# A change to a kernel

A Trainium2 kernel in Tile for eight cores. Each change is traced through the code before it is run; then its result is given, and at the end why.

## The inputs

From the reference program:

~~~python
kernel_name = 'mk_audio_tower_d1_tok_audfeat512_r4_a30714'
~~~

The reference program's inputs, by name, type and shape, before any split over the cores:

~~~text
x: bfloat16 [64, 375, 128]
L0_tok_W: bfloat16 [128, 2048]
L0_tok_b: bfloat16 [128]
L0_attn_w_qkv: bfloat16 [128, 384]
L0_attn_w_out: bfloat16 [128, 128]
L0_attn_b_out: bfloat16 [128]
L0_ffn_w1: bfloat16 [64, 128, 256]
L0_ffn_b1: bfloat16 [64, 256]
L0_ffn_w2: bfloat16 [64, 256, 128]
L0_ffn_b2: bfloat16 [64, 128]
L0_ffn_router_w: bfloat16 [128, 64]
L0_ffn_router_b: bfloat16 [64]
~~~

## The kernel

This version passes the check below.

~~~python
import numpy as np
import ml_dtypes
from concourse import mybir
BF = mybir.dt.bfloat16
F32 = mybir.dt.float32
AF = mybir.ActivationFunctionType
OP = mybir.AluOpType
AX = mybir.AxisListType
NP = 4
NT = 46
TOK = 368
E = 64
H = 256
D = 128
def input_shard_spec():
    return {"x": (("core_a", "core_b", "hbm"), None, None)}
def _consts():
    bf = ml_dtypes.bfloat16
    ident = np.eye(128, dtype=np.float32)
    kmask = np.zeros((128, 8, NT), np.float32)
    for h in range(8):
        kmask[16 * h:16 * h + 16, h, :] = 0.25
    vmask = np.zeros((128, 34), np.float32)
    vmask[0:46, 0:16] = 1.0
    vmask[46:92, 16:32] = 1.0
    vmask[0:46, 32] = 1.0
    vmask[46:92, 33] = 1.0
    sel = np.eye(128, dtype=np.float32)
    sel[127, :] = -1.0
    sel[:, 127] = 0.0
    allc = np.concatenate([ident, sel, kmask.reshape(128, -1), vmask], axis=1)
    return allc.astype(bf)
def kernel(tc, ins, outs):
    nc = tc.nc
    x, out = ins["x"], outs[0]
    ctab = nc.inline_tensor(_consts(), name="ctab")
    NC_ = 256 + 8 * NT + 34
    NEV = 16
    ET = mybir.EngineType
    GT = 184
    CE = 16
    dcomb = [nc.dram_tensor(f"dcomb{g}", [E, GT], BF) for g in range(2)]
    with tc.sbuf_pool(name="big", bufs=1) as big, tc.sbuf_pool(name="wk", bufs=2) as wk, \
            tc.manual_schedule(engines={ET.PE, ET.Activation, ET.DVE, ET.Pool}):
        cst = big.tile([128, NC_], BF, name="cst")
        ident = cst[:, 0:128]
        sel = cst[:, 128:256]
        kmask = cst[:, 256:256 + 8 * NT]
        vmask = cst[:, 256 + 8 * NT:NC_]
        X = big.tile([96, NP, 8, 128], BF, name="X")
        xT = [big.tile([128, 1032], BF, name=f"xT{j}") for j in range(NP)]
        xTv = [t[:, 0:1024].rearrange("d (r s m) -> d r s m", r=8, s=2) for t in xT]
        xf = x[:, :, :].flatten().rearrange("(r d) -> r d", d=128)
        Wsb = big.tile([128, 2048], BF, name="Wsb")
        wqkv = big.tile([128, 384], BF, name="wqkv")
        wout = big.tile([128, 128], BF, name="wout")
        brow = big.tile([1, 2, 128], BF, name="brow")
        rw = big.tile([128, E], BF, name="rw")
        rbrow = big.tile([1, E], BF, name="rbrow")
        rlast = big.tile([1, E], BF, name="rlast")
        b2sb = big.tile([E, D], BF, name="b2sb")
        w1 = big.tile([128, E, H], BF, name="w1")
        w2 = big.tile([128, E, 2, D], BF, name="w2")
        w1d, w2d, b1d = ins["L0_ffn_w1"], ins["L0_ffn_w2"], ins["L0_ffn_b1"]
        def xrows(b, n):
            return xf[375 * b:375 * b + n, :].rearrange("(m r) d -> m (r d)", r=8)
        def load_x1(s, j):
            nc.sync.dma_start(out=X[48 * s:48 * s + 48, j].rearrange("m r d -> m (r d)"), in_=xrows(2 * j + s, 384))
        wz = big.tile([128, 512], BF, name="wz")
        nc.vector.memset(wz[:], 0.0)
        nc.vector.memset(X[64:96, 3, :, :], 0.0)
        nc.scalar.dma_start(out=cst[:, 0:128], in_=ctab[:, 0:128])
        nc.scalar.dma_start(out=Wsb[:, 0:1024], in_=ins["L0_tok_W"][:, 0:1024])
        nc.scalar.dma_start(out=Wsb[:, 1024:2048], in_=ins["L0_tok_W"][:, 1024:2048])
        nc.scalar.dma_start(out=cst[:, 128:NC_], in_=ctab[:, 128:NC_])
        for j in range(3):
            load_x1(0, j)
            load_x1(1, j)
        load_x1(0, 3)
        nc.sync.dma_start(out=X[48:80, 3].rearrange("m r d -> m (r d)"), in_=xrows(7, 256))
        nc.sync.dma_start(out=X[80:94, 3].rearrange("m r d -> m (r d)"),
                          in_=xf[2625 + 256:2625 + 368, :].rearrange("(m r) d -> m (r d)", r=8))
        nc.sync.dma_start(out=X[94:95, 3, 0:7].rearrange("m r d -> m (r d)"),
                          in_=xf[2625 + 368:3000, :].rearrange("(m r) d -> m (r d)", r=7))
        nc.gpsimd.dma_start(out=brow[:, 0], in_=ins["L0_tok_b"][:].unsqueeze(0))
        nc.gpsimd.dma_start(out=brow[:, 1], in_=ins["L0_attn_b_out"][:].unsqueeze(0))
        nc.gpsimd.dma_start(out=rlast[:], in_=ins["L0_ffn_router_w"][127:128, :])
        nc.gpsimd.dma_start(out=rbrow[:], in_=ins["L0_ffn_router_b"][:].unsqueeze(0))
        nc.gpsimd.dma_start(out=wqkv[:], in_=ins["L0_attn_w_qkv"][:, :])
        nc.gpsimd.dma_start(out=rw[:], in_=ins["L0_ffn_router_w"][:, :])
        nc.gpsimd.dma_start(out=wout[:], in_=ins["L0_attn_w_out"][:, :])
        nc.gpsimd.dma_start(out=b2sb[:], in_=ins["L0_ffn_b2"][:, :])
        nc.sync.dma_start(out=w1[127:128, :, :], in_=b1d[:, :].unsqueeze(0))
        lbs = {}
        NS = 5
        def load_w1r(k, eng):
            sl = slice(8 * k, 8 * k + 8)
            eng.dma_start(out=w1[0:112, sl], in_=w1d[sl, 0:112, :].rearrange("e d h -> d e h"))
            eng.dma_start(out=w1[112:127, sl], in_=w1d[sl, 112:127, :].rearrange("e d h -> d e h"))
        def load_lb(k, eng):
            sl = slice(8 * k, 8 * k + 8)
            lb = wk.tile([128, 8, H], BF, name="lb", bufs=4)
            lbs[k] = lb
            if 8 * k < NEV:
                eng.dma_start(out=lb[:], in_=w1d[sl].rearrange("e d h -> d e h"))
            else:
                eng.dma_start(out=lb[:], in_=w1d[sl, 127:128, :].rearrange("e d h -> d e h").to_broadcast([128, 8, H]))
        def load_w1(k, eng):
            if 8 * k >= NEV:
                load_w1r(k, eng)
            load_lb(k, eng)
        def load_w2(k, eng):
            sl = slice(8 * k, 8 * k + 8)
            eng.dma_start(out=w2[:, sl], in_=w2d[sl].rearrange("e (p c) d -> p e c d", c=2))
        for k in range(NS):
            load_w1(k, nc.sync)
            if k == 2:
                for q in range(3):
                    load_w2(q, nc.sync)
            elif k > 2:
                load_w2(k, nc.sync)
        load_w1r(5, nc.sync)
        nc.scalar.preload_act_table_set("natural_log_exp_and_others")
        ones = big.tile([1, 128], BF, name="ones")
        nc.vector.memset(ones[:], 1.0)
        x2 = [big.tile([128, 2, 128], BF, name=f"x2_{g}") for g in range(2)]
        eps = big.tile([128, 1], F32, name="eps")
        nc.vector.memset(eps[:], 1e-5)
        mhalf = big.tile([128, 2], F32, name="mhalf")
        nc.vector.memset(mhalf[:], -0.5)
        for j in range(NP):
            nc.vector.memset(xT[j][:, 0:1024].rearrange("d (a m) -> d a m", m=64)[:, :, 48:64], 0.0)
            nc.vector.memset(xT[j][:, 1024:1032], 0.0)
        for g in range(2):
            nc.vector.memset(x2[g][:, :, 127:128], 1.0)
        Vbd = [big.tile([92, 2, 2, 4, 34], BF, name=f"Vbd{g}") for g in range(2)]
        rwp = big.tile([128, E], BF, name="rwp")
        x2T = [big.tile([128, 2, 2, NT], BF, name=f"x2T{g}") for g in range(2)]
        hb = [big.tile([128, 2, 128], BF, name=f"hb{g}") for g in range(2)]
        WT = big.tile([128, 16, 128], BF, name="WT")
        combT = [big.tile([E, 2, 2 * NT], BF, name=f"combT{g}") for g in range(2)]
        ysb = [big.tile([128, GT], BF, name=f"ysb{g}") for g in range(2)]
        osb = [big.tile([92, 2 * D], BF, name=f"osb{g}") for g in range(2)]
        every = [big.tile([92, 8, 2 * D], BF, name=f"every{g}") for g in range(2)]
        nsub = [NEV // 4]
        nev = [0]
        def w1_sub(n=1):
            for _ in range(n):
                i = nsub[0]
                if i >= 16:
                    return
                sl = slice(4 * i, 4 * i + 4)
                nc.gpsimd.tensor_tensor(w1[0:127, sl], w1[0:127, sl], lbs[i // 2][0:127, 4 * (i % 2):4 * (i % 2) + 4],
                                        op=OP.subtract)
                nsub[0] += 1
        with tc.psum_pool(name="ph", bufs=1) as ph:
            hpt = [ph.tile([128, 512], F32, name=f"hps{g}") for g in range(2)]
            hps = [hpt[j // 2][:, 128 * (j % 2):128 * (j % 2) + 128] for j in range(NP)]
            y = hpt[0][:].rearrange("p (g t) -> p g t", g=2)[:, :, 0:GT]
            T = [dict(), dict()]
            wt = [None]
            def warm(n, w=128):
                for _ in range(n):
                    nc.tensor.matmul(wt[0][:, 0:w], wz[:, 0:128], wz[:, 0:w], start=True, stop=True,
                                     skip_group_check=True)
            pools = [None, None]
            def ptile(g, shape, dt=F32):
                return pools[g].tile(shape, dt, name="p", tag="p")
            def stats(g, nm):
                mv = wk.tile([128, 2, 2], F32, name=nm + "v", bufs=2)
                st = wk.tile([128, 2, 6], F32, name=nm + "s", bufs=2)
                for a in range(2):
                    nc.vector.bn_stats(st[:, a], hps[2 * g + a])
                for a in range(2):
                    nc.vector.bn_aggr(mv[:, a], st[:, a])
                T[g]["mv"] = mv
            def rstd(g, nm):
                r1 = wk.tile([128, 2], F32, name=nm + "m", bufs=2)
                nc.scalar.activation(r1[:], T[g]["mv"][:, :, 1], AF.Ln, bias=eps[:])
                r2 = wk.tile([128, 2], F32, name=nm + "e", bufs=2)
                nc.scalar.activation(r2[:], r1[:], AF.Exp, scale=-0.5)
                T[g]["rs"] = r2
            evq = []
            def EVm(n=1):
                for _ in range(n):
                    i = nev[0]
                    if 2 * i >= NEV:
                        return
                    pe = ptile(1, [128, 512])
                    nc.tensor.matmul(pe[:], sel, lbs[i // 4][:, 2 * (i % 4):2 * (i % 4) + 2].rearrange("p e h -> p (e h)"),
                                     start=True, stop=True)
                    evq.append((i, pe))
                    nev[0] += 1
            def EVa(n=1):
                for _ in range(n):
                    if evq:
                        i, pe = evq.pop(0)
                        nc.scalar.copy(w1[0:127, 2 * i:2 * i + 2].rearrange("p e h -> p (e h)"), pe[0:127, :])
            def EV(n=1):
                for _ in range(n):
                    EVm()
                    EVa()
            def rstd_pool(g, nm):
                r1 = wk.tile([128, 2], F32, name=nm + "m", bufs=2)
                nc.gpsimd.tensor_scalar(r1[:], T[g]["mv"][:, :, 1], 1e-5, None, op0=OP.add)
                r2 = wk.tile([128, 2], F32, name=nm + "e", bufs=2)
                nc.gpsimd.tensor_tensor(r2[:], r1[:], mhalf[:], op=OP.pow)
                T[g]["rs"] = r2
            def xpose_w(i):
                pt = ptile(0, [128, 4, 128], BF)
                Wv = Wsb[:].rearrange("e (d p) -> e p d", p=16)
                for q in range(4):
                    nc.tensor.transpose(pt[:, q], Wv[:, 4 * i + q, :], ident[:, :])
                if i % 2 == 1:
                    nc.scalar.copy(WT[:, 4 * i:4 * i + 4], pt[:])
                else:
                    nc.vector.tensor_copy(WT[:, 4 * i:4 * i + 4], pt[:])
            def s_x(j):
                g = j // 2
                pt = ptile(g, [128, 8, 96], BF)
                for r in range(8):
                    nc.tensor.transpose(pt[:, r], X[:, j, r, :], ident[0:96, 0:96])
                pv = pt[:].rearrange("d r (s m) -> d r s m", s=2)
                if j == 0:
                    nc.vector.tensor_copy(xTv[j][:, :, :, 0:48], pv)
                else:
                    nc.scalar.copy(xTv[j][:, :, :, 0:48], pv)
                nc.vector.memset(xTv[j][:, 7, :, 46:47], 0.0)
            def s_patch(j):
                if True:
                    nc.tensor.matmul(hps[j], ones[:], brow[:, 0], start=(j % 2 == 0), stop=False, skip_group_check=True)
                    for p in range(16):
                        o = 128 * (p % 8) + p // 8
                        nc.tensor.matmul(hps[j], xT[j][:, o:o + 128], WT[:, p], start=False, stop=(p == 15),
                                         skip_group_check=True)
            def s_ln1(g):
                stats(g, "a")
            def s_rs1(g):
                rstd(g, "a")
            def s_nb(g):
                nb = wk.tile([128, 1], F32, name="nb", bufs=4)
                nc.vector.scalar_tensor_tensor(nb[:], T[g]["mv"][:, 1, 0:1], -1.0, T[g]["rs"][:, 1:2], op0=OP.mult, op1=OP.mult)
                T[g]["nb"] = nb
            def norm(g, out0, out1, w):
                s_nb(g)
                nc.vector.tensor_scalar(out0, hps[2 * g][:, 0:w], T[g]["mv"][:, 0, 0:1], T[g]["rs"][:, 0:1],
                                        op0=OP.subtract, op1=OP.mult)
                nc.scalar.activation(out1, hps[2 * g + 1][:, 0:w], AF.Identity, scale=T[g]["rs"][:, 1:2], bias=T[g]["nb"][:])
            def s_st(g, a):
                if a == 0:
                    T[g]["mv"] = wk.tile([128, 2, 2], F32, name="av", bufs=2)
                    T[g]["st"] = wk.tile([128, 2, 6], F32, name="as", bufs=2)
                nc.vector.bn_stats(T[g]["st"][:, a], hps[2 * g + a])
            def s_ag(g):
                for a in range(2):
                    nc.vector.bn_aggr(T[g]["mv"][:, a], T[g]["st"][:, a])
            def s_hn(g):
                hn = wk.tile([128, 2, 128], BF, name="hn", bufs=2)
                norm(g, hn[:, 0], hn[:, 1], 128)
                T[g]["hn"] = hn
            def s_hnT(g):
                pt = ptile(g, [128, 2, 128], BF)
                for a in range(2):
                    nc.tensor.transpose(pt[:, a], T[g]["hn"][:, a], ident[:, :])
                hnT = wk.tile([128, 4, 64], BF, name="hnT", bufs=2)
                nc.scalar.copy(hnT[:].rearrange("p s n -> p (s n)"), pt[:].rearrange("p a n -> p (a n)"))
                T[g]["hnT"] = hnT
            def s_qk(g):
                hf = T[g]["hnT"][:].rearrange("p s n -> p (s n)")
                pq = ptile(g, [128, 2, 256])
                nc.tensor.matmul(pq[:, 1], wqkv[:, 128:256], hf, start=True, stop=True)
                nc.tensor.matmul(pq[:, 0], wqkv[:, 0:128], hf, start=True, stop=True)
                kT = wk.tile([128, 4, 64], BF, name="kT", bufs=2)
                nc.scalar.copy(kT[:].rearrange("p s n -> p (s n)"), pq[:, 1])
                qT = wk.tile([128, 4, 64], BF, name="qT", bufs=2)
                nc.scalar.copy(qT[:].rearrange("p s n -> p (s n)"), pq[:, 0])
                T[g].update(kT=kT, qT=qT)
            def s_hnd(g):
                hnd = wk.tile([128, 4, 2, NT], BF, name="hnd", bufs=2)
                nc.vector.tensor_copy(hnd[:], T[g]["hnT"][:, :, 0:NT].unsqueeze(2).to_broadcast([128, 4, 2, NT]))
                T[g]["hnd"] = hnd
            def s_kbd(g, a):
                if a == 0:
                    T[g]["Kbd"] = [None, None]
                Kbd = wk.tile([128, 2, 8, NT], BF, name="Kbd", bufs=4)
                nc.vector.tensor_tensor(
                    Kbd[:],
                    T[g]["kT"][:, 2 * a:2 * a + 2, 0:NT].unsqueeze(2).to_broadcast([128, 2, 8, NT]),
                    kmask.rearrange("p (h k) -> p h k", h=8).unsqueeze(1).to_broadcast([128, 2, 8, NT]), op=OP.mult)
                T[g]["Kbd"][a] = Kbd
            def s_S(g, a):
                ps = ptile(g, [128, 8, NT])
                for s in range(2):
                    nc.tensor.matmul(ps[64 * s:64 * s + 64].rearrange("p h k -> p (h k)"),
                                     T[g]["qT"][:, 2 * a + s], T[g]["Kbd"][a][:, s].rearrange("p h k -> p (h k)"),
                                     start=True, stop=True)
                T[g]["ps", a] = ps
            def s_mx(g, a):
                mx = wk.tile([128, 8], F32, name="mx", bufs=4)
                nc.vector.tensor_reduce(mx[:], T[g]["ps", a][:], op=OP.max, axis=AX.X)
                T[g]["mx", a] = mx
            def s_sub(g, a):
                sx = wk.tile([128, 8, NT], F32, name="sx", bufs=4)
                nc.vector.tensor_tensor(sx[:], T[g]["ps", a][:], T[g]["mx", a][:].unsqueeze(2).to_broadcast([128, 8, NT]),
                                        op=OP.subtract)
                T[g]["sx", a] = sx
            def s_V(g):
                pv = ptile(g, [92, 4, 128])
                for s in range(4):
                    nc.tensor.matmul(pv[:, s], T[g]["hnd"][:, s].rearrange("p a n -> p (a n)"), wqkv[:, 256:384],
                                     start=True, stop=True, skip_group_check=True)
                T[g]["pv"] = pv
            def s_Vm(g):
                pv = T[g]["pv"]
                nc.vector.tensor_tensor(
                    Vbd[g][:, :, :, :, 0:32].rearrange("p a s g c -> p (a s g) c"),
                    pv[:].rearrange("p s (g c) -> p (s g) c", c=32),
                    vmask[0:92, 0:32].unsqueeze(1).to_broadcast([92, 16, 32]), op=OP.mult)
            def s_exp(g, a):
                P = wk.tile([128, 8 * NT], BF, name="P", bufs=4)
                nc.scalar.activation(P[:], T[g]["sx", a][:].rearrange("p h k -> p (h k)"), AF.Exp)
                T[g]["P", a] = P
            def s_PT(g, a, eng):
                if a == 0:
                    T[g]["PT"] = wk.tile([92, 2, 4, 128], BF, name="PT", bufs=2)
                pp = ptile(g, [92, 4, 128], BF)
                for q in range(4):
                    nc.tensor.transpose(pp[:, q], T[g]["P", a][:, 92 * q:92 * q + 92], ident[:, :])
                if eng == "a":
                    nc.scalar.copy(T[g]["PT"][:, a], pp[:])
                else:
                    nc.vector.tensor_copy(T[g]["PT"][:, a], pp[:])
            def s_PV(g):
                po = ptile(g, [128, 2, 4, 34])
                for a in range(2):
                    for s in range(2):
                        for q in range(4):
                            nc.tensor.matmul(po[64 * s:64 * s + 64, a, q], T[g]["PT"][:, a, q, 64 * s:64 * s + 64],
                                             Vbd[g][:, a, s, q], start=True, stop=True, skip_group_check=True)
                ri = wk.tile([128, 8, 2], F32, name="ri", bufs=2)
                pog = po[:].rearrange("p a q c -> p (a q) c")
                nc.vector.reciprocal(ri[:], pog[:, :, 32:34])
                on = wk.tile([128, 2, 128], BF, name="on", bufs=2)
                nc.vector.tensor_tensor(
                    on[:].rearrange("p a (q b c) -> p (a q) b c", q=4, b=2),
                    pog[:, :, 0:32].rearrange("p g (b c) -> p g b c", b=2),
                    ri[:].unsqueeze(3).to_broadcast([128, 8, 2, 16]), op=OP.mult)
                T[g]["on"] = on
            def s_oT(g):
                pt = ptile(g, [128, 2, 128], BF)
                for a in range(2):
                    nc.tensor.transpose(pt[:, a], T[g]["on"][:, a], ident[:, :])
                oT = wk.tile([128, 2, 128], BF, name="oT", bufs=2)
                nc.scalar.copy(oT[:], pt[:])
                T[g]["oT"] = oT
            def s_bo(g):
                for a in range(2):
                    nc.tensor.matmul(hps[2 * g + a], ones[:], brow[:, 1], start=False, stop=False, skip_group_check=True)
            def s_out(g):
                for a in range(2):
                    nc.tensor.matmul(hps[2 * g + a], T[g]["oT"][:, a], wout[:], start=False, stop=True,
                                     skip_group_check=True)
            def s_ln2(g):
                stats(g, "b")
            def s_rs2(g):
                rstd(g, "b")
            def s_x2(g):
                norm(g, x2[g][:, 0, 0:127], x2[g][:, 1, 0:127], 127)
            def s_x2T(g):
                pt = ptile(g, [128, 2, 2, 64], BF)
                for a in range(2):
                    nc.tensor.transpose(pt[:, a].rearrange("p s n -> p (s n)"), x2[g][:, a], ident[:, :])
                nc.vector.tensor_copy(x2T[g][:], pt[:, :, :, 0:NT])
                nc.scalar.copy(hb[g][:], hpt[g][:, 0:256].rearrange("p (a d) -> p a d", a=2))
            def s_logit(g):
                pl = ptile(g, [92, 2, E])
                for a in range(2):
                    nc.tensor.matmul(pl[:, a], x2T[g][:, a].rearrange("p s n -> p (s n)"), rwp[:], start=True, stop=True,
                                     skip_group_check=True)
                nm = wk.tile([92, 2], F32, name="nm", bufs=2)
                nc.vector.tensor_reduce(nm[:], pl[:], op=OP.max, axis=AX.X, negate=True)
                nl = wk.tile([92, 2, E], F32, name="nl", bufs=2)
                nc.vector.tensor_scalar(nl[:], pl[:], -1.0, None, op0=OP.mult)
                T[g].update(nl=nl, pl=pl, nm=nm)
            def s_e1(g):
                e1 = wk.tile([92, 2, E], F32, name="e1", bufs=2)
                sm = wk.tile([92, 2], F32, name="sm", bufs=2)
                for a in range(2):
                    nc.scalar.activation(e1[:, a], T[g]["pl"][:, a], AF.Exp, bias=T[g]["nm"][:, a:a + 1],
                                         accum_out=sm[:, a:a + 1])
                T[g].update(e1=e1, sm=sm)
            def s_th1(g):
                nh = wk.tile([92, 2], F32, name="nh", bufs=1)
                nc.vector.tensor_scalar(nh[:], T[g]["nm"][:], 0.5, None, op0=OP.mult)
                th = wk.tile([92, 2, E], F32, name="th", bufs=2)
                for a in range(2):
                    nc.scalar.activation(th[:, a], T[g]["pl"][:, a], AF.Tanh, bias=nh[:, a:a + 1], scale=0.5)
                T[g]["th"] = th
            def s_th2(g, nm):
                th = T[g]["th"]
                nc.vector.tensor_scalar(th[:], th[:], -1.0, 1.0, op0=OP.mult, op1=OP.add)
                re = wk.tile([92, 2, E], F32, name="re", bufs=2)
                nc.vector.reciprocal(re[:], th[:])
                ex = wk.tile([92, 2, E], F32, name=nm, bufs=2)
                nc.vector.tensor_scalar(ex[:], re[:], 2.0, -1.0, op0=OP.mult, op1=OP.add)
                T[g][nm] = ex
            def s_th3(g):
                sm = wk.tile([92, 2], F32, name="sm", bufs=2)
                nc.vector.tensor_reduce(sm[:], T[g]["e1"][:], op=OP.add, axis=AX.X)
                r1 = wk.tile([92, 2], F32, name="r1", bufs=2)
                nc.vector.reciprocal(r1[:], sm[:])
                nc.vector.tensor_scalar(r1[:], r1[:], 0.5, None, op0=OP.mult)
                r2 = wk.tile([92, 2], F32, name="r2", bufs=2)
                nc.vector.tensor_scalar(r2[:], r1[:], -1.0, None, op0=OP.mult)
                th = wk.tile([92, 2, E], F32, name="th", bufs=2)
                for a in range(2):
                    nc.scalar.activation(th[:, a], T[g]["e1"][:, a], AF.Tanh, scale=r1[:, a:a + 1], bias=r2[:, a:a + 1])
                T[g]["th"] = th
            def s_top(g, rnd):
                nl = T[g]["nl"]
                m8 = wk.tile([92, 2, 8], F32, name="m8", bufs=4)
                for a in range(2):
                    nc.vector.max(m8[:, a], nl[:, a])
                if rnd == 2:
                    nc.vector.memset(m8[:, :, 6:8], 3.0e38)
                for a in range(2):
                    nc.vector.match_replace(nl[:, a], m8[:, a], nl[:, a], -3.0e38)
            def s_top0(g):
                s_top(g, 0)
            def s_r(g):
                r1 = wk.tile([92, 2], F32, name="r1", bufs=2)
                nc.vector.reciprocal(r1[:], T[g]["sm"][:])
                r2 = wk.tile([92, 2], F32, name="r2", bufs=2)
                nc.vector.tensor_scalar(r2[:], r1[:], -1.0, None, op0=OP.mult)
                T[g].update(r1=r1, r2=r2)
            def s_z(g):
                r1, r2 = T[g]["r1"], T[g]["r2"]
                z = wk.tile([92, 2, E], F32, name="z", bufs=2)
                for a in range(2):
                    nc.scalar.activation(z[:, a], T[g]["e1"][:, a], AF.Exp, scale=r1[:, a:a + 1], bias=r2[:, a:a + 1])
                T[g]["z"] = z
            def s_top1(g):
                s_top(g, 1)
            def s_top2(g):
                s_top(g, 2)
            def s_comb(g):
                cw = wk.tile([92, 2, E], F32, name="cw", bufs=2)
                cs = wk.tile([92, 2], F32, name="cs", bufs=2)
                for a in range(2):
                    nc.vector.scalar_tensor_tensor(cw[:, a], T[g]["nl"][:, a], -1.0e38, T[g]["z"][:, a], op0=OP.is_gt,
                                                   op1=OP.mult, accum_out=cs[:, a:a + 1])
                rc = wk.tile([92, 2], F32, name="rc", bufs=2)
                nc.vector.reciprocal(rc[:], cs[:])
                cmb = wk.tile([92, 2, E], BF, name="cmb", bufs=2)
                nc.vector.tensor_tensor(cmb[:], cw[:], rc[:].unsqueeze(2).to_broadcast([92, 2, E]), op=OP.mult)
                T[g]["cmb"] = cmb
            def s_combT(g):
                pc = ptile(1, [E, 2, 92], BF)
                for a in range(2):
                    nc.tensor.transpose(pc[:, a], T[g]["cmb"][:, a], ident[0:92, 0:92])
                nc.vector.tensor_copy(combT[g][:], pc[:])
                nc.sync.dma_start(out=dcomb[g][:, :], in_=combT[g][:].rearrange("e a t -> e (a t)"))
            cbs = {}
            def s_cb(g, lo, hi):
                cb = wk.tile([128, CE, GT], BF, name="cb", bufs=6)
                nc.sync.dma_start(out=cb[:, 0:hi - lo], in_=dcomb[g][lo:hi, :].unsqueeze(0).to_broadcast([128, hi - lo, GT]))
                for e in range(lo, hi):
                    cbs[(g, e)] = (cb, e - lo)
            def s_y0(g):
                yg = y[:, g]
                nc.tensor.matmul(yg, b2sb[:], combT[g][:].rearrange("e a t -> e (a t)"), start=(g == 0), stop=False,
                                 skip_group_check=True)
                iv = ident.rearrange("p (s n) -> p s n", s=2)[:, :, 0:NT]
                for a in range(2):
                    nc.tensor.matmul(y[:, g, 92 * a:92 * a + 92], hb[g][:, a], iv, start=False, stop=False,
                                     skip_group_check=True)
            stages = [s_patch, s_ln1, s_rs1, s_hn, s_hnT, s_qk, s_kbd, s_S, s_V, s_exp, s_PT, s_PV, s_oT, s_out,
                      s_ln2, s_rs2, s_x2, s_x2T, s_logit, s_top0, s_z, s_top1, s_top2, s_comb]
            with tc.psum_pool(name="pB", bufs=2) as pB:
                pools[1] = pB
                with tc.psum_pool(name="pA", bufs=3) as pA, tc.psum_pool(name="pW", bufs=1) as pW:
                    wt[0] = pW.tile([128, 512], F32, name="wt")
                    pools[0] = pA
                    warm(5, 512)
                    s_x(0)
                    warm(2, 512)
                    s_x(1)
                    warm(2, 512)
                    xpose_w(0)
                    xpose_w(1)
                    xpose_w(2)
                    xpose_w(3)
                    nc.vector.tensor_copy(
                        Vbd[0][:, :, :, :, 32:34].rearrange("p a s g c -> p (a s g) c"),
                        vmask[0:92, 32:34].unsqueeze(1).to_broadcast([92, 16, 2]))
                    nc.vector.tensor_copy(
                        Vbd[1][:, :, :, :, 32:34].rearrange("p a s g c -> p (a s g) c"),
                        vmask[0:92, 32:34].unsqueeze(1).to_broadcast([92, 16, 2]))
                    pr = ptile(0, [128, E])
                    nc.tensor.matmul(pr[:], ones[:], rlast[:], start=True, stop=True)
                    nc.vector.tensor_tensor(rwp[:], rw[:], pr[:], op=OP.subtract)
                    nc.gpsimd.dma_start(out=rwp[127:128, :], in_=rbrow[:])
                    s_x(2)
                    s_x(3)
                    for j in range(NP):
                        s_patch(j)
                    s_ln1(0)
                    s_rs1(0)
                    s_hn(0)
                    s_st(1, 0)
                    s_hnT(0)
                    EVm(2)
                    s_st(1, 1)
                    s_ag(1)
                    s_hnd(0)
                    s_qk(0)
                    s_rs1(1)
                    s_kbd(0, 0)
                    s_kbd(0, 1)
                    warm(3)
                    s_S(0, 0)
                    s_S(0, 1)
                    s_hn(1)
                    EVa(2)
                    s_mx(0, 0)
                    s_V(0)
                    s_hnT(1)
                    s_sub(0, 0)
                    s_mx(0, 1)
                    s_exp(0, 0)
                    s_bo(0)
                    s_qk(1)
                    s_sub(0, 1)
                    s_Vm(0)
                    s_PT(0, 0, "v")
                    s_exp(0, 1)
                    s_PT(0, 1, "v")
                    EV(1)
                    w1_sub(4)
                    s_hnd(1)
                    s_kbd(1, 0)
                    s_PV(0)
                    EV(1)
                    s_kbd(1, 1)
                    s_S(1, 0)
                    s_oT(0)
                    s_mx(1, 0)
                    s_out(0)
                    s_bo(1)
                    EV(1)
                    s_ln2(0)
                    s_rs2(0)
                    s_sub(1, 0)
                    s_S(1, 1)
                    EV(1)
                    s_x2(0)
                    s_mx(1, 1)
                    s_x2T(0)
                    s_exp(1, 0)
                    s_sub(1, 1)
                    s_logit(0)
                    EVm(1)
                    s_e1(0)
                    s_exp(1, 1)
                    s_r(0)
                    s_top0(0)
                    EVa(1)
                    s_z(0)
                    s_top1(0)
                    s_top2(0)
                    s_comb(0)
                    EV(1)
                    w1_sub(2)
                with tc.psum_pool(name="pf", bufs=2) as pf:
                    Bst = [lambda: (s_V(1), s_Vm(1)), lambda: s_PT(1, 0, "a"), lambda: s_PT(1, 1, "v"), lambda: s_PV(1), lambda: s_oT(1),
                           lambda: s_out(1), lambda: (s_ln2(1), rstd_pool(1, "b")), lambda: s_x2(1), lambda: s_x2T(1),
                           lambda: s_logit(1), lambda: (s_th1(1), s_top0(1)), lambda: s_th2(1, "e1"), lambda: s_th3(1),
                           lambda: s_top1(1), lambda: s_th2(1, "z"), lambda: s_top2(1), lambda: s_comb(1), lambda: s_combT(1)]
                    items = [(g, i) for g in range(2) for i in range(E // 2)]
                    NI = len(items)
                    NPE = 4
                    G = {}
                    G2 = {}
                    CP = {}
                    mp = [0]
                    qp = [0]
                    def mult(n):
                        g, i = items[n]
                        if n < NPE:
                            cbe = CP.pop(n)[:]
                        else:
                            cb, o = cbs[(g, 2 * i)]
                            cbe = cb[:, o:o + 2].rearrange("p e t -> p (e t)")
                        g2 = wk.tile([128, 2, 2 * GT], BF, name="g2", bufs=4)
                        nc.vector.tensor_tensor(g2[:], G.pop(n)[:], cbe.unsqueeze(1).to_broadcast([128, 2, 2 * GT]), op=OP.mult)
                        G2[n] = g2
                    def cpm(n):
                        g, i = items[n]
                        cp = ptile(1, [128, 2 * GT])
                        for q in range(2):
                            nc.tensor.matmul(cp[:, GT * q:GT * q + GT], ident[0:E, 2 * i + q:2 * i + q + 1].to_broadcast([E, 128]),
                                             combT[g][:].rearrange("e a t -> e (a t)"), start=True, stop=True,
                                             skip_group_check=True)
                        CP[n] = cp
                    def mm1(n):
                        g, i = items[n]
                        hh = pf.tile([128, 2, 512], F32, name="hh")
                        for q in range(2):
                            for c in range(2):
                                nc.tensor.matmul(hh[:, c, GT * q:GT * q + GT],
                                                 w1[:, 2 * i + q, :].rearrange("d (p c) -> d c p", c=2)[:, c],
                                                 x2T[g][:].rearrange("p a s n -> p (a s n)"), start=True, stop=True,
                                                 skip_group_check=True)
                        gt = wk.tile([128, 2, 2 * GT], BF, name="g", bufs=6)
                        nc.scalar.activation(gt[:], hh[:, :, 0:2 * GT], AF.Gelu)
                        G[n] = gt
                    def mm2(n):
                        g, i = items[n]
                        g2 = G2.pop(n)
                        if i == 0:
                            s_y0(g)
                        for q in range(2):
                            for c in range(2):
                                nc.tensor.matmul(y[:, g], w2[:, 2 * i + q, c], g2[:, c, GT * q:GT * q + GT], start=False,
                                                 stop=(i == E // 2 - 1 and q == 1 and c == 1), skip_group_check=True)
                    def fin1(g):
                        nc.scalar.copy(ysb[g][:], y[:, g])
                    def fin2(g):
                        po = ptile(1, [92, 2, D], BF)
                        for k in range(2):
                            nc.tensor.transpose(po[:, k], ysb[g][:].rearrange("d (i k) -> d k i", k=2)[:, k], ident[:, :])
                        nc.vector.tensor_copy(osb[g][:], po[:].rearrange("p k d -> p (k d)"))
                    def lag(n):
                        return 2
                    for n in range(NI + 8):
                        if n >= 2 and n % 4 != 3 and Bst:
                            Bst.pop(0)()
                        if n < NI:
                            mm1(n)
                        L = lag(n)
                        while mp[0] <= min(n - L, NI - 1):
                            m = mp[0]
                            if m < NPE:
                                cpm(m)
                            mult(m)
                            mp[0] += 1
                        while qp[0] <= min(n - L - 1, NI - 1):
                            mm2(qp[0])
                            if qp[0] == 31:
                                fin1(0)
                            if qp[0] == 33:
                                fin2(0)
                            qp[0] += 1
                        if n == 1:
                            s_combT(0)
                            load_lb(5, nc.sync)
                            s_cb(0, 2 * NPE, 16)
                            s_cb(0, 16, 32)
                            load_w2(5, nc.sync)
                            s_cb(0, 32, 48)
                            load_w1(6, nc.sync)
                            s_cb(0, 48, 56)
                            load_w1(7, nc.sync)
                            load_w2(6, nc.sync)
                            s_cb(0, 56, 64)
                            load_w2(7, nc.sync)
                            w1_sub(2)
                        elif 12 < n < 30 and n % 2 == 0:
                            w1_sub(1)
                        if n > 1 and not Bst and (1, 0) not in cbs:
                            for k in range(4):
                                s_cb(1, CE * k, CE * k + CE)
                        if mp[0] == NI and qp[0] == NI:
                            break
                    fin1(1)
                    fin2(1)
        ov = out[:, :, :].flatten().rearrange("(r g i f) -> g i r f", r=8, g=2, f=2 * D) if len(out.shape) == 3 else \
            out[:, :].flatten().rearrange("(r g i f) -> g i r f", r=8, g=2, f=2 * D)
        with tc.collective(replica_groups=[list(range(8))], shared_outs=[every[0][:], every[1][:]], sems=2) as cc:
            for g in range(2):
                sem = cc.sems[g]
                inc = cc.remote_dma_broadcast_einops(every[g][:], osb[g][:], remote_sem=sem, repeat="R p f -> S p R f")
                cc.wait_inc(sem, inc, acquire=[every[g][:]])
        for g in range(2):
            nc.sync.dma_start(out=ov[g], in_=every[g][:])
~~~

## The check

Each version is built for the chip and then run in the instruction-level simulator with its race detector on. The run must end, and the outputs must be finite and agree with the reference within bounds. A version can fail by a data race, a semaphore race, a deadlock, NaN or inf, wrong values, a read of memory that it has not written, or a refusal by the build. The simulator fills memory that was never written with NaN and refuses most reads of bytes that still belong to an earlier tile. Tile gives a tile its slot at its first write; tiles of one tag take their slots in the order in which the code first writes them, while other ready work may be reordered; a deadlock over slots is found when the kernel is built.

## Change 1, to the kernel above

~~~diff
--- before.py
+++ after.py
@@ -25,17 +25,14 @@
     vmask[46:92, 16:32] = 1.0
     vmask[0:46, 32] = 1.0
     vmask[46:92, 33] = 1.0
-    sel = np.eye(128, dtype=np.float32)
-    sel[127, :] = -1.0
-    sel[:, 127] = 0.0
-    allc = np.concatenate([ident, sel, kmask.reshape(128, -1), vmask], axis=1)
+    allc = np.concatenate([ident, kmask.reshape(128, -1), vmask], axis=1)
     return allc.astype(bf)
 def kernel(tc, ins, outs):
     nc = tc.nc
     x, out = ins["x"], outs[0]
     ctab = nc.inline_tensor(_consts(), name="ctab")
-    NC_ = 256 + 8 * NT + 34
-    NEV = 16
+    NC_ = 128 + 8 * NT + 34
+    NPB = 4
     ET = mybir.EngineType
     GT = 184
     CE = 16
@@ -44,9 +41,8 @@
             tc.manual_schedule(engines={ET.PE, ET.Activation, ET.DVE, ET.Pool}):
         cst = big.tile([128, NC_], BF, name="cst")
         ident = cst[:, 0:128]
-        sel = cst[:, 128:256]
-        kmask = cst[:, 256:256 + 8 * NT]
-        vmask = cst[:, 256 + 8 * NT:NC_]
+        kmask = cst[:, 128:128 + 8 * NT]
+        vmask = cst[:, 128 + 8 * NT:NC_]
         X = big.tile([96, NP, 8, 128], BF, name="X")
         xT = [big.tile([128, 1032], BF, name=f"xT{j}") for j in range(NP)]
         xTv = [t[:, 0:1024].rearrange("d (r s m) -> d r s m", r=8, s=2) for t in xT]
@@ -90,36 +86,33 @@
         nc.gpsimd.dma_start(out=rw[:], in_=ins["L0_ffn_router_w"][:, :])
         nc.gpsimd.dma_start(out=wout[:], in_=ins["L0_attn_w_out"][:, :])
         nc.gpsimd.dma_start(out=b2sb[:], in_=ins["L0_ffn_b2"][:, :])
+        lrow = []
+        for k in range(NPB):
+            lr = wk.tile([1, 8, H], BF, name="lr", tag="cb", bufs=6)
+            nc.scalar.dma_start(out=lr[:], in_=ins["L0_ffn_w1"][8 * k:8 * k + 8, 127:128, :].rearrange("e d h -> d e h"))
+            lrow.append(lr)
         nc.sync.dma_start(out=w1[127:128, :, :], in_=b1d[:, :].unsqueeze(0))
         lbs = {}
-        NS = 5
+        NS = 4
         def load_w1r(k, eng):
             sl = slice(8 * k, 8 * k + 8)
             eng.dma_start(out=w1[0:112, sl], in_=w1d[sl, 0:112, :].rearrange("e d h -> d e h"))
             eng.dma_start(out=w1[112:127, sl], in_=w1d[sl, 112:127, :].rearrange("e d h -> d e h"))
         def load_lb(k, eng):
-            sl = slice(8 * k, 8 * k + 8)
-            lb = wk.tile([128, 8, H], BF, name="lb", bufs=4)
-            lbs[k] = lb
-            if 8 * k < NEV:
-                eng.dma_start(out=lb[:], in_=w1d[sl].rearrange("e d h -> d e h"))
-            else:
-                eng.dma_start(out=lb[:], in_=w1d[sl, 127:128, :].rearrange("e d h -> d e h").to_broadcast([128, 8, H]))
+            lbs[k] = wk.tile([128, 8, H], BF, name="lb", bufs=4)
+            eng.dma_start(out=lbs[k][:], in_=w1d[8 * k:8 * k + 8, 127:128, :].rearrange("e d h -> d e h").to_broadcast([128, 8, H]))
         def load_w1(k, eng):
-            if 8 * k >= NEV:
-                load_w1r(k, eng)
-            load_lb(k, eng)
+            load_w1r(k, eng)
+            if k >= NPB:
+                load_lb(k, eng)
         def load_w2(k, eng):
             sl = slice(8 * k, 8 * k + 8)
             eng.dma_start(out=w2[:, sl], in_=w2d[sl].rearrange("e (p c) d -> p e c d", c=2))
+        for k in range(NPB):
+            lbs[k] = wk.tile([128, 8, H], BF, name="lb", bufs=4)
         for k in range(NS):
             load_w1(k, nc.sync)
-            if k == 2:
-                for q in range(3):
-                    load_w2(q, nc.sync)
-            elif k > 2:
-                load_w2(k, nc.sync)
-        load_w1r(5, nc.sync)
+            load_w2(k, nc.sync)
         nc.scalar.preload_act_table_set("natural_log_exp_and_others")
         ones = big.tile([1, 128], BF, name="ones")
         nc.vector.memset(ones[:], 1.0)
@@ -142,16 +135,16 @@
         ysb = [big.tile([128, GT], BF, name=f"ysb{g}") for g in range(2)]
         osb = [big.tile([92, 2 * D], BF, name=f"osb{g}") for g in range(2)]
         every = [big.tile([92, 8, 2 * D], BF, name=f"every{g}") for g in range(2)]
-        nsub = [NEV // 4]
-        nev = [0]
+        nsub = [0]
         def w1_sub(n=1):
             for _ in range(n):
                 i = nsub[0]
                 if i >= 16:
                     return
                 sl = slice(4 * i, 4 * i + 4)
-                nc.gpsimd.tensor_tensor(w1[0:127, sl], w1[0:127, sl], lbs[i // 2][0:127, 4 * (i % 2):4 * (i % 2) + 4],
-                                        op=OP.subtract)
+                eng = nc.vector if i >= 14 else nc.gpsimd
+                eng.tensor_tensor(w1[0:127, sl], w1[0:127, sl], lbs[i // 2][0:127, 4 * (i % 2):4 * (i % 2) + 4],
+                                  op=OP.subtract)
                 nsub[0] += 1
         with tc.psum_pool(name="ph", bufs=1) as ph:
             hpt = [ph.tile([128, 512], F32, name=f"hps{g}") for g in range(2)]
@@ -180,26 +173,6 @@
                 r2 = wk.tile([128, 2], F32, name=nm + "e", bufs=2)
                 nc.scalar.activation(r2[:], r1[:], AF.Exp, scale=-0.5)
                 T[g]["rs"] = r2
-            evq = []
-            def EVm(n=1):
-                for _ in range(n):
-                    i = nev[0]
-                    if 2 * i >= NEV:
-                        return
-                    pe = ptile(1, [128, 512])
-                    nc.tensor.matmul(pe[:], sel, lbs[i // 4][:, 2 * (i % 4):2 * (i % 4) + 2].rearrange("p e h -> p (e h)"),
-                                     start=True, stop=True)
-                    evq.append((i, pe))
-                    nev[0] += 1
-            def EVa(n=1):
-                for _ in range(n):
-                    if evq:
-                        i, pe = evq.pop(0)
-                        nc.scalar.copy(w1[0:127, 2 * i:2 * i + 2].rearrange("p e h -> p (e h)"), pe[0:127, :])
-            def EV(n=1):
-                for _ in range(n):
-                    EVm()
-                    EVa()
             def rstd_pool(g, nm):
                 r1 = wk.tile([128, 2], F32, name=nm + "m", bufs=2)
                 nc.gpsimd.tensor_scalar(r1[:], T[g]["mv"][:, :, 1], 1e-5, None, op0=OP.add)
@@ -462,7 +435,7 @@
                 nc.sync.dma_start(out=dcomb[g][:, :], in_=combT[g][:].rearrange("e a t -> e (a t)"))
             cbs = {}
             def s_cb(g, lo, hi):
-                cb = wk.tile([128, CE, GT], BF, name="cb", bufs=6)
+                cb = wk.tile([128, CE, GT], BF, name="cb", tag="cb", bufs=6)
                 nc.sync.dma_start(out=cb[:, 0:hi - lo], in_=dcomb[g][lo:hi, :].unsqueeze(0).to_broadcast([128, hi - lo, GT]))
                 for e in range(lo, hi):
                     cbs[(g, e)] = (cb, e - lo)
@@ -502,6 +475,13 @@
                     nc.gpsimd.dma_start(out=rwp[127:128, :], in_=rbrow[:])
                     s_x(2)
                     s_x(3)
+                    for k in range(NPB):
+                        nc.gpsimd.partition_broadcast(lbs[k][:].rearrange("p e h -> p (e h)"),
+                                                      lrow[k][:].rearrange("p e h -> p (e h)"))
+                    load_w1(4, nc.sync)
+                    load_w2(4, nc.sync)
+                    load_w1r(5, nc.sync)
+                    w1_sub(9)
                     for j in range(NP):
                         s_patch(j)
                     s_ln1(0)
@@ -509,19 +489,18 @@
                     s_hn(0)
                     s_st(1, 0)
                     s_hnT(0)
-                    EVm(2)
+                    warm(6)
                     s_st(1, 1)
                     s_ag(1)
                     s_hnd(0)
                     s_qk(0)
+                    warm(10)
                     s_rs1(1)
                     s_kbd(0, 0)
                     s_kbd(0, 1)
-                    warm(3)
                     s_S(0, 0)
                     s_S(0, 1)
                     s_hn(1)
-                    EVa(2)
                     s_mx(0, 0)
                     s_V(0)
                     s_hnT(1)
@@ -530,47 +509,46 @@
                     s_exp(0, 0)
                     s_bo(0)
                     s_qk(1)
+                    warm(6)
                     s_sub(0, 1)
                     s_Vm(0)
                     s_PT(0, 0, "v")
+                    warm(6)
                     s_exp(0, 1)
                     s_PT(0, 1, "v")
-                    EV(1)
-                    w1_sub(4)
+                    warm(6)
                     s_hnd(1)
                     s_kbd(1, 0)
                     s_PV(0)
-                    EV(1)
+                    warm(4)
                     s_kbd(1, 1)
                     s_S(1, 0)
                     s_oT(0)
+                    warm(5)
                     s_mx(1, 0)
                     s_out(0)
                     s_bo(1)
-                    EV(1)
                     s_ln2(0)
                     s_rs2(0)
                     s_sub(1, 0)
                     s_S(1, 1)
-                    EV(1)
+                    warm(16)
                     s_x2(0)
                     s_mx(1, 1)
                     s_x2T(0)
+                    warm(4)
                     s_exp(1, 0)
                     s_sub(1, 1)
                     s_logit(0)
-                    EVm(1)
+                    warm(5)
                     s_e1(0)
                     s_exp(1, 1)
                     s_r(0)
                     s_top0(0)
-                    EVa(1)
                     s_z(0)
                     s_top1(0)
                     s_top2(0)
                     s_comb(0)
-                    EV(1)
-                    w1_sub(2)
                 with tc.psum_pool(name="pf", bufs=2) as pf:
                     Bst = [lambda: (s_V(1), s_Vm(1)), lambda: s_PT(1, 0, "a"), lambda: s_PT(1, 1, "v"), lambda: s_PV(1), lambda: s_oT(1),
                            lambda: s_out(1), lambda: (s_ln2(1), rstd_pool(1, "b")), lambda: s_x2(1), lambda: s_x2T(1),
~~~

### Trace

1. The diff, in order.
   - `_consts` drops `sel`; `NC_` becomes 128 + 368 + 34 = 530; `kmask` and `vmask` move down 128 columns; `NEV` goes and `NPB = 4` comes.
   - Four `lr` tiles [1, 8, 256] BF enter `wk` under tag "cb", filled by ACT-queue DMAs.
   - `NS` becomes 4; `load_lb` always does the row-127 broadcast; `load_w1` loads `w1r` for every k and `lb` only for k >= 4; `lbs[0..3]` are declared without a write; the `load_w2` order changes.
   - `nsub` starts at 0; `w1_sub` uses DVE for i >= 14.
   - `EVm`, `EVa`, `EV`, `evq` and `nev` go. `cb` gets an explicit tag.
   - After `s_x(3)`: four `partition_broadcast`, `load_w1(4)`, `load_w2(4)`, `load_w1r(5)`, `w1_sub(9)`.
   - `warm` calls replace the EV calls.

2. Constants. `ctab` is now 128 + 368 + 34 = 530 columns, equal to `NC_`. The DMAs fill `cst[:, 0:128]` and `cst[:, 128:NC_]`, so every byte is written. `kmask` is 128:496 and `vmask` 496:530, matching the concatenation. Is a removed name still used? `sel`, `NEV`, `nev` and `evq` occurred only in removed or rewritten lines, and all nine EV, EVm and EVa calls in the schedule are struck. Closed.

3. `lr` tiles. One needs 8*256*2 = 4096 bytes per partition; `cb` needs 16*184*2 = 5888, so the "cb" slots do not grow. `cst` shrinks by 256 bytes, so SBUF use falls. The source `w1[8k:8k+8, 127:128, :]` rearranges to [1, 8, 256], equal to the destination, in the same dtype that the old `lb` loads copied without a cast. The ACT DMA waits on no data and on no held slot.

4. Could tag "cb" deadlock? First writes run lr0..lr3, then five `cb` for g = 0 (8-16, 16-32, 32-48, 48-56, 56-64), then four for g = 1. Two slots are free for the first two `cb`. The third to fifth need `lr` slots, whose only reader is the Pool broadcast, and that waits only on the `lr` DMA and earlier Pool work. The first `cb` of g = 1 takes the last `lr` slot; the next three wait for `mult` to finish with g = 0 tiles, whose inputs are already resident. No cycle.

5. `partition_broadcast`. Output is `lbs[k]` viewed [128, 2048], input `lrow[k]` viewed [1, 2048], both SBUF, so the PSUM ban for GpSimd in the Trainium skill is not touched. All 128 partitions are written before `w1_sub` reads 0:127. A later Pool instruction reads what this one wrote; the Trainium skill (GPSIMD) warns that consecutive Pool instructions do not order different cores, but the operands are Tile tiles, so the read-after-write gets its semaphore. The Trainium skill does not say which dtypes or sizes this particular instruction takes; nothing printed shows a conflict.

6. `lb` slots: tag "lb", bufs=4. First writes in order: broadcasts into lb0..lb3, then the SP DMA into lb4 from `load_w1(4)`. Is lb4 a cycle? It needs lb0 released, hence `w1_sub` i = 0 and 1. On Pool these precede i = 8, the first reader of lb4, and wait only for earlier Pool work and for `w1r(0)`, issued in the opening loop by SP. The Pool chain is: broadcasts, i = 0..7 (needing `w1r(0..3)`), then i = 8, needing lb4 and `w1r(4)`. SP may stall at lb4, with `w1r(0..3)` already issued ahead. No cycle. lb5, lb6 and lb7 need lb1, lb2 and lb3, released by i = 3, 5 and 7, all inside `w1_sub(9)`.

7. Subtract before use: does some expert reach `mm1` unsubtracted? Group i holds experts 4i..4i+3 and is first read by `mm1(2i)`. i = 0..8 are traced before the loop. At n = 1 `w1_sub(2)` does 9 and 10, needed at n = 18 and 20. Then n = 14, 16, 18, 20, 22 do 11, 12, 13, 14, 15, needed at 22, 24, 26, 28, 30. The count reaches 16, each in time. Is any subtract traced before its load? i = 8 and 9 follow `load_w1(4)`; i = 10 and 11 follow `load_w1r(5)` and `load_lb(5)`; i = 12 to 15 follow `load_w1(6)` and `load_w1(7)` at n = 1, and `load_lb(5)` precedes `w1_sub(2)` there. Ordered.

8. Values. Experts 0..15 were formed by `sel` (row p minus row 127) and cast to BF; now BF minus BF on Pool, as experts 16..63 already were. Row 127 of `w1` comes from `b1d`; `w1r` writes 0:112 and 112:127 and the subtract covers 0:127, so the bias row survives. `w1r` now runs for k = 0 and 1 too, so no row of `w1` is left unwritten. Closed.

9. DVE for i = 14 and 15: both inputs are SBUF starting at partition 0, the same quadrant, so the hang condition in the Trainium skill's VectorE page needs a different start and does not arise. Does DVE wait on something behind itself? It needs `w1r(7)` and lb7. The code traces those at n = 1 behind g = 0 `cb` loads that depend on `s_combT(0)`, earlier on DVE. No cycle.

10. `load_w2`: k = 0..3 in the loop, 4 after `s_x(3)`, 5..7 at n = 1. All 64 experts are covered before `mm2` reads them.

11. PSUM. `ph` 2 + `pB` 2 + `pA` 3 + `pW` 1 = 8 banks. `warm` writes only `wt`, in its own bank, with no reader, and the last `warm(5)` is inside the `pW` block. Removing the EV tiles from `pB` leaves its order s_x(2), s_x(3), hnT(1), qk(1), S(1,0), S(1,1), V(1). `s_V(1)` takes the slot freed by `s_sub(1, 0)`, which DVE reaches without V. No new wait appears. Lost waits: EVa ordered `w1` writes on ACT against `mm1`; the Pool subtract now gives that edge through Tile.

12. Weighing. Space, slots, order, coverage and values all close. The riskiest new access is the late first write of lb4 against lb0, closed by `w1_sub(9)` running i = 0 and 1 on Pool ahead of i = 8. What remains is builder acceptance of `partition_broadcast`, on which no printed line speaks against it. The forecast is a pass.

Verdict before the run: it passes the check (chance of passing: 82 in 100).

### Result

The version passed the check.

## Why change 1 passed

A near version deadlocked:

~~~text
concourse.bass_interp.DeadlockException: Deadlock detected!
Tile lb_310 (needed by I-311, InstPartitionBroadcast from kernel.py::479) is waiting for a slot of tag 'lb' (without tag= or offset=, a tile's tag is its name) of pool 'wk' (bufs=4); all of that tag's slots are held by lb_166, lb_304, lb_306, lb_308.
If the tiles on a line above must be live at the same time, raise bufs= for their tag or give some of them another tag.
Core 0, ins I-312, InstTensorTensor from kernel.py::145 deadlocked waiting for instruction I-311, InstPartitionBroadcast from kernel.py::479 to start in instruction I-312
[cut]
~~~

From that version to this one:

~~~diff
--- before.py
+++ after.py
@@ -94,5 +94,5 @@
         nc.sync.dma_start(out=w1[127:128, :, :], in_=b1d[:, :].unsqueeze(0))
         lbs = {}
-        NS = 5
+        NS = 4
         def load_w1r(k, eng):
             sl = slice(8 * k, 8 * k + 8)
@@ -109,8 +109,9 @@
             sl = slice(8 * k, 8 * k + 8)
             eng.dma_start(out=w2[:, sl], in_=w2d[sl].rearrange("e (p c) d -> p e c d", c=2))
+        for k in range(NPB):
+            lbs[k] = wk.tile([128, 8, H], BF, name="lb", bufs=4)
         for k in range(NS):
             load_w1(k, nc.sync)
             load_w2(k, nc.sync)
-        load_w1r(5, nc.sync)
         nc.scalar.preload_act_table_set("natural_log_exp_and_others")
         ones = big.tile([1, 128], BF, name="ones")
@@ -476,7 +477,9 @@
                     s_x(3)
                     for k in range(NPB):
-                        lbs[k] = wk.tile([128, 8, H], BF, name="lb", bufs=4)
                         nc.gpsimd.partition_broadcast(lbs[k][:].rearrange("p e h -> p (e h)"),
                                                       lrow[k][:].rearrange("p e h -> p (e h)"))
+                    load_w1(4, nc.sync)
+                    load_w2(4, nc.sync)
+                    load_w1r(5, nc.sync)
                     w1_sub(9)
                     for j in range(NP):
~~~

The place most likely to break is the shared tag "lb" with `bufs=4`: lb4 is filled by an SP DMA that waits on no data but needs its slot, while lb0 to lb3 are filled by Pool broadcasts.

What keeps it right is that `load_w1(4, nc.sync)` now stands after the four `nc.gpsimd.partition_broadcast` calls. The first writes are therefore lb0, lb1, lb2, lb3, lb4. Of these five only lb4 must wait for a slot, and it waits for lb0, whose readers are `w1_sub` trips 0 and 1. Those precede trip 8, the first reader of lb4, on Pool.

In the near version `NS = 5` makes the opening loop run `load_w1(4, nc.sync)`, so lb4 is written first. The message shows four holders. At most three of them can be the other broadcasts' tiles, and `load_lb(5)` comes only at n = 1, so the far lower lb_166 is that early tile and lb_304, lb_306 and lb_308 are the first three broadcasts. The fourth broadcast, I-311, asks for lb_310. The early tile is released only after trips 8 and 9 and the other three only after trips 0 to 5, all of which stand behind I-311 on Pool: I-312, a subtract, waits for I-311 to start. That closes the cycle.

The rule comes from the message (slots held until released) and the stated first-write order. The added early `wk.tile` calls only name the tiles, since a slot is given at the first write.

On a chip. No chip run of this version is shown, and a pass in the simulator leaves that open.

The trace in hindsight. The forecast was right. Step 6 decided it: it lists the first writes as lb0 to lb3, then lb4, and shows that trips 0 and 1 come before trip 8 on Pool. Steps 4 and 7 recount correctly: four `lr` and nine `cb` tiles; trips 9 and 10 at n = 1 and trips 11 to 15 at n = 14 to 22.

One step is false. Step 11 says removing the EV tiles "leaves its order s_x(2), s_x(3), hnT(1), qk(1), S(1,0), S(1,1), V(1)"; `s_combT(0)`, called at n = 1 before the first `Bst` entry, also takes a `pB` tile, and `cpm(0)` to `cpm(3)` take more. The sentence after it in step 11 is false for the same reason: `s_combT(0)` takes the slot freed by `s_sub(1, 0)`, and `s_V(1)` takes the one freed by `s_sub(1, 1)`, which DVE also reaches without V. The conclusion was not harmed.

Step 5 left open whether the builder accepts `partition_broadcast`; the pass settles that for build and simulator.

To carry over. When some tiles of a tag are filled by another engine and a later one by a DMA that can run early, list the tag's first writes in code order and check that each slot wait ends in readers that do not stand behind the waiting tile's own first write or its reader.
